# A change to a kernel

A Trainium2 kernel in raw Bass. Each change is traced through the code before it is run; then its result is given, and at the end why.

## The inputs

From the reference program:

~~~python
kernel_name = 'mk_gnn_ffn_d4_gnn_r8_af9ec4'
~~~

The reference program's inputs, by name, type and shape:

~~~text
x: float32 [384, 512]
src: int32 [6144]
dst: int32 [6144]
L0_gnn_Wv: float32 [512, 512]
L0_gnn_bv: float32 [512]
L0_gnn_Ww: float32 [1024, 1024]
L0_gnn_bw: float32 [1024]
L0_gnn_Wa: float32 [128, 1]
L0_gnn_ba: float32 [1]
L0_gnn_gamma: float32 [512]
L0_gnn_beta: float32 [512]
L1_gnn_W0: float32 [512, 512]
L1_gnn_b0: float32 [512]
L1_gnn_W1: float32 [512, 512]
L1_gnn_b1: float32 [512]
L1_gnn_W2: float32 [512, 512]
L1_gnn_b2: float32 [512]
L1_gnn_gn_weight: float32 [512]
L1_gnn_gn_bias: float32 [512]
L1_gnn_gn_mean_scale: float32 [512]
L1_ffn_w_up: float32 [256, 512]
L1_ffn_w_down: float32 [512, 256]
L2_gnn_W: float32 [512, 512]
L2_gnn_b: float32 [512]
L2_ffn_w_gating: float32 [512, 6]
L2_ffn_gamma: float32 [512]
L2_ffn_w1: float32 [6, 512, 256]
L2_ffn_w2: float32 [6, 256, 512]
L3_gnn_W_self: float32 [512, 512]
L3_gnn_W_neigh: float32 [512, 512]
L3_gnn_bias: float32 [512]
L3_gnn_gamma: float32 [512]
L3_gnn_beta: float32 [512]
L3_ffn_gate_w: float32 [64, 512]
L3_ffn_gate_b: float32 [64]
L3_ffn_w1: float32 [64, 512, 256]
L3_ffn_w3: float32 [64, 512, 256]
L3_ffn_w2: float32 [64, 256, 512]
~~~

## The kernel

This version passes the check below. Parts that the changes do not touch are left out, as marked.

~~~python
from contextlib import ExitStack
import concourse.bass as bass
from concourse import mybir
N = 384
D = 512
E = 6144
P = 128
NT = N // P
KD = D // P
ET = E // P
H = 8
HD = D // H
# ... lines 13 to 20 left out
EPS = 1e-5
# ... lines 22 to 28 left out
BY_PE = tuple(range(7, ET, 8))
BY_DMA = tuple(t for t in range(ET) if t not in BY_PE)
# ... lines 31 to 57 left out
AX = mybir.AxisListType.X
def build(nc, a, out):
    ctx = ExitStack()
    with ctx:
# ... lines 62 to 64 left out
        def S(name):
            if name not in sems:
                sems[name] = ctx.enter_context(nc.semaphore(name))
            return sems[name]
# ... lines 69 to 74 left out
        with nc.sbuf_tensor("R1", [P, 18432], f32) as R1:
# ... lines 76 to 78 left out
        with nc.sbuf_tensor("R2", [P, 18688], f32) as R2:
# ... lines 80 to 85 left out
        late = [sb(f"late{j}", n) for j, n in enumerate((3328, 3200, 3072))]
        cnt_s, cntI_s, wq = late[0][:, 0:NT * N], late[0][:, NT * N:2 * NT * N], late[0][:, 2304:3328].bitcast(bf16)
# ... lines 88 to 101 left out
        e_i = sb("e_i", 3 * ET, i32)
        e_f = sb("e_f", 4 * ET)
        e_h = sb("e_h", 2 * ET, f16)
# ... lines 105 to 110 left out
        x3 = x_s[:, :].rearrange("p (t d) -> p t d", t=NT)
        xn3 = xn_s[:, :].rearrange("p (t d) -> p t d", t=NT)
        xT = xT_s[:, :].rearrange("p (k n) -> p k n", k=KD)
        cnt = cnt_s[:, :].rearrange("p (t n) -> p t n", t=NT)
        cntI = cntI_s[:, :].rearrange("p (t n) -> p t n", t=NT)
        src_i, dst_i, row_i = (e_i[:, j * ET:(j + 1) * ET] for j in range(3))
        src_f, dst_f, key_f, dup_f = (e_f[:, j * ET:(j + 1) * ET] for j in range(4))
        src_h, dst_h = e_h[:, 0:ET], e_h[:, ET:2 * ET]
# ... lines 119 to 124 left out
        dup_s = R2[:, 1024:1536].bitcast(bf16)
        prod = [R2[:, 1536:2560], r1(ROW * NGD, 1024)]
        lsc = prod[0]
        ab = [R2[:, 2560 + ROW * j:2560 + ROW * j + ROW] for j in range(NT)] + [R2[:, 15384 + ROW * j:15384 + ROW * j + ROW] for j in range(NT)]
        oh_pe = R2[:, 5656:6040].bitcast(bf16).rearrange("p (s n) -> p s n", s=2)
        nodes_oh = r1(17464, 768).rearrange("p (s t e) -> p s t e", s=2, t=NT)
        ga = [r1(10240 + ROW * j, ROW) for j in range(7)] + [R2[:, 12288 + ROW * j:12288 + ROW * j + ROW] for j in range(3)]
        ga += [late[0][:, ROW * j:ROW * j + ROW] for j in range(3)] + [late[1][:, ROW * j:ROW * j + ROW] for j in range(2)]
        gd = [r1(ROW * j, ROW) for j in range(NGD)]
        mt = [r1(3072 * j, 3072).rearrange("p (n h) -> p n h", h=H) for j in range(NT)]
        mtf = [r1(3072 * j, 3072) for j in range(NT)]
        half_max = R2[:, 1024:2560]
        pT = [xT_s[:, 512 * j:512 * j + 512] for j in range(3)] + [r1(10240 + 512 * j, 512) for j in range(15)]
        wbuf = [r1(3072 * j, 3072) for j in range(5)] + [R2[:, 7680 + 3072 * j:10752 + 3072 * j] for j in range(3)] + [own[:, 0:3072] for own in late]
        w13 = [w[:, 0:2048].rearrange("p (k n) -> p k n", k=KD) for w in wbuf]
        w2e = [w[:, 2048:3072].rearrange("p (c n) -> p c n", c=2) for w in wbuf]
        L1W = R2[:, 0:6144].rearrange("p (l k n) -> p l k n", l=3, k=KD)
        F2W2 = R2[:, 0:6144].rearrange("p (e c n) -> p e c n", e=E2, c=2)
        F2W1 = R2[:, 6144:12288].rearrange("p (e k n) -> p e k n", e=E2, k=KD)
        L2W = R2[:, 12288:14336].rearrange("p (k n) -> p k n", k=KD)
        L3S = R2[:, 14336:16384].rearrange("p (k n) -> p k n", k=KD)
        L3N = R2[:, 16384:18432].rearrange("p (k n) -> p k n", k=KD)
        gateW = R2[:, 18432:18688].rearrange("p (k n) -> p k n", k=KD)
        B0 = 6144
        V = [R2[:, o:o + H * HV].rearrange("p (h c) -> p h c", c=HV) for o in (B0, B0 + H * HV, B0 + 5120)]
        wu = R2[:, B0 + 1536:B0 + 2560]
        wd = R2[:, B0 + 2560:B0 + 3584]
        bvr = R2[:, B0 + 3584:B0 + 4096]
        g0r = R2[:, B0 + 4096:B0 + 4608]
# ... lines 154 to 159 stand in the diff
        ye = R2[:, 2560:4096].rearrange("p (t d) -> p t d", t=NT)
        yr = R2[:, 4096:5632].rearrange("p (t d) -> p t d", t=NT)
        xws = WK[:, 0:1536].rearrange("p (t d) -> p t d", t=NT)
        gT = WK[:, 1536:3072].rearrange("p (k n) -> p k n", k=KD)
        y6 = R2[:, 12288:13824].rearrange("p (t d) -> p t d", t=NT)
        ye7 = R2[:, 4096:5632].rearrange("p (t d) -> p t d", t=NT)
        hid = [WK[:, 768 * j:768 * j + 768].rearrange("p (c n) -> p c n", c=2) for j in range(2)]
        xg = [R2[:, D * j:D * j + D] for j in range(NXG)]
        xeT = [R2[:, 2048 + D * j:2048 + D * j + D].rearrange("p (k n) -> p k n", k=KD) for j in range(2)]
        act = [R2[:, 3072 + F3 * j:3072 + F3 * j + F3] for j in range(2)]
        hmid = [R2[:, 3584 + F3 * j:3584 + F3 * j + F3] for j in range(2)]
        hT = [R2[:, 4096 + F3 * j:4096 + F3 * j + F3].rearrange("p (c n) -> p c n", c=2) for j in range(2)]
        y_part = [[RESULTS[:, D * (2 * j + c):D * (2 * j + c) + D] for c in range(2)] for j in range(2)]
        spread = [SPREAD[:, N * j:N * j + N] for j in range(NSM)]
        rest_y, rest_oh = R2[:, 4608:5120], R2[:, 5120:5120 + N]
        slot_oh = [R2[:, 16896 + N // 2 * j:16896 + N // 2 * (j + 1)].bitcast(bf16).rearrange("p (t n) -> p t n", t=NT) for j in range(NOH)]
        first_oh = xg[0][:, 0:N].rearrange("p (t n) -> p t n", t=NT)
        b2r, b3r, g3r, be3r = (rows[:, D * j:D * j + D] for j in range(4))
        bcol = [cols[:, KD * j:KD * j + KD] for j in range(7)]
        xq = WK[:, 0:768].bitcast(bf16).rearrange("p (t d) -> p t d", t=NT)
        xqT = WK[:, 768:1536].bitcast(bf16).rearrange("p (k n) -> p k n", k=KD)
        hb = WK[:, 1536:2304].rearrange("p (t f) -> p t f", t=NT)
        hq = WK[:, 2304:2688].bitcast(bf16).rearrange("p (t f) -> p t f", t=NT)
        hqT = WK[:, 2688:3072].bitcast(bf16).rearrange("p (c n) -> p c n", c=2)
        hr, hd = (xT_s[:, 768 * j:768 * j + 768].rearrange("p (t f) -> p t f", t=NT) for j in range(2))
        wuq = wq[:, 0:1024].rearrange("p (k n) -> p k n", k=KD)
        wdq = wq[:, 1024:2048].rearrange("p (c n) -> p c n", c=2)
        wg_s = sb("wg_s", KD * E2)
        wg = wg_s[:, :].rearrange("p (k n) -> p k n", k=KD)
# ... lines 189 to 211 left out
        pb = [ctx.enter_context(nc.psum_tensor(f"bank{j}", [P, 512], f32)) for j in range(8)]
# ... lines 213 to 226 left out
        def V_(name, n):
            if name not in small:
                small[name] = sm[:, used[0]:used[0] + n]
                used[0] += n
                assert used[0] <= 1536
            return small[name]
# ... lines 233 to 235 left out
        def rest(eng, one_expert, before=None, after=None):
# ... lines 237 to 248 left out
        def _(sp):
            ww = a["L0_Ww"].rearrange("(c p) n -> p c n", p=P)
            sp.dma_start(x3[:, 0], xin[0:P, :]).then_inc(S("x_loaded0"), 16)
            sp.dma_start(Ww[:, 0:4, 0:D], ww[:, 0:4, 0:D]).then_inc(S("Ww_loaded_src0"), 16)
            sp.dma_start(x3[:, 1:NT], xin[P:N, :].rearrange(tiles, p=P)).then_inc(S("x_loaded1"), 16)
# ... lines 254 to 267 left out
            sp.dma_start(Wv, a["L0_Wv"].rearrange(chunks, p=P)).then_inc(S("value_bit_loaded"), 16)
            for row, name in ((bvr, "L0_bv"), (g0r, "L0_gamma"), (b0r, "L0_beta")):
                sp.dma_start(row, a[name].partition_broadcast(P)).then_inc(S("value_bit_loaded"), 16)
            sp.dma_start(wu.rearrange("p (k n) -> p k n", k=KD), a["L1_wu"].rearrange(chunks, p=P)).then_inc(S("value_bit_loaded"), 16)
            sp.dma_start(wd.rearrange("p (k n) -> p k n", k=2), a["L1_wd"].rearrange(chunks, p=P)).then_inc(S("value_bit_loaded"), 16)
# ... lines 273 to 280 left out
            for j in range(2):
                sp.wait_ge(S(f"scores_stored{j}"), 8 * ET)
# ... lines 283 to 287 left out
            for j, name in enumerate(("L2_b", "L3_bias", "L3_gamma", "L3_beta")):
# ... lines 289 to 314 left out
            for t in range(NT):
                sp.wait_ge(S("xn_ready"), nth("8", t + 1))
                own = tok_tab[0:2 * P, :].rearrange("(p c) d -> p c d", c=2)[:, 0, :] if t == 0 else tok_tab[P + P * t:2 * P + P * t, :]
                sp.dma_start(own, xn3[:, t]).then_inc(S("tokens_stored"), 16)
# ... lines 319 to 343 left out
            for t in range(NT):
                sp.wait_ge(S("x_ready"), NT * 7 + t + 1)
                sp.dma_start(out[P * t:P * t + P, :], x3[:, t]).then_inc(S("out_stored"), 16)
            sp.wait_ge(S("out_stored"), 16 * NT)
        @block.gpsimd
        def _(pool):
# ... lines 350 to 373 left out
            for c, value in enumerate((TOK, N * K3, 0, 0)):
# ... lines 375 to 408 left out
            def scatter_score(t):
                pool.wait_ge(S("w_ready"), t + 1)
# ... lines 411 to 434 left out
            while scattered < ET:
# ... lines 436 to 478 left out
        def _(pe):
            def transposes(norm, t, src=xn3):
# ... lines 481 to 526 left out
            def turn_onehots(t):
                i = BY_PE.index(t)
                pe.wait_ge(S("pe_onehot_ready"), i + 1)
                if i:
                    pe.wait_ge(S("w_ready"), BY_PE[i - 1] + 1)
# ... lines 532 to 542 left out
                        pe.wait_ge(S("V_ready"), i)
                b, s = share // NT, share % NT
                own = nodes_oh[:, b, s, :]
                for half in range(2):
                    last = pe.matmul(pb[3 + half][:, :], own, ab[share][:, D * half:D * half + D], start=(share == 0), stop=(share == 2 * NT - 1))
                last = pe.matmul(pb[5][:, 400:400 + H], own, ab[share][:, 2 * D:ROW], start=(share == 0), stop=(share == 2 * NT - 1), skip_group_check=True)
                if share == 2 * NT - 1:
                    last.then_inc(S("edge_rows_psum"), 1)
            def project_v(v):
                pe.wait_ge(S("value_bit_loaded"), 96)
                pe.wait_ge(S("prod_ready"), BY_PE[v] + 1)
                project(v, 4, xT, Wv).then_inc(S("V_psum"), 1)
            pe.wait_ge(S("src_half_ready"), 2 * NT)
            pe.wait_ge(S("dst_half_ready"), 2 * NT)
            for e in range(ET):
                own = oh_pe if e in BY_PE else oh[:, e % 2]
                if e not in BY_PE:
                    pe.wait_ge(S("onehot_ready"), e + 1)
                for s in range(NT):
                    last = pe.matmul(pb[s][:, 0:N], own[:, 0, P * s:P * s + P], own[:, 1, :],
                                     start=(e == 0), stop=(e == ET - 1), skip_group_check=True)
                last.then_inc(S("onehot_used"), 1)
                if e % 4 == 3 and DUP_EARLY <= (e + 1) // 4 < ET // 4:
                    keys((e + 1) // 4)
                ahead = [t for t in BY_PE if 0 <= t - e <= LEAD]
                if ahead:
                    if ahead[0] - e == LEAD:
                        turn_onehots(ahead[0])
                    for share in SHARES.get(ahead[0] - e, ()):
# ... lines 572 to 585 stand in the diff
                pe.wait_ge(S("shifted_ready"), NT * i + c + 1)
                for half in range(2):
                    u = 2 * (NT * i + c) + half
                    if u >= 2:
                        pe.wait_ge(S("probs_ready"), u - 1)
                    for j in range(4):
                        last = pe.transpose(pb[u % 2][:, P * j:P * j + P], mt[i][:, P * c:P * c + P, 4 * half + j], ident[:, :])
                    last.then_inc(S("scoresT_psum"), 1)
            def attend(i, c):
                pe.wait_ge(S("probs_ready"), 2 * (NT * i + c) + 2)
                if i == NT - 1 and c == 0:
                    pe.wait_ge(S("half_sc_ready"), 1)
                for h in range(H):
                    last = pe.matmul(pb[2 + 2 * i + h // 4][:, HV * (h % 4):HV * (h % 4) + HV], pT[2 * (NT * i + c) + h // 4][:, P * (h % 4):P * (h % 4) + P],
                                     V[c][:, h, :], start=(c == 0 and h % 4 == 0), stop=(c == NT - 1), skip_group_check=True)
                if c == NT - 1:
                    last.then_inc(S("attended_psum"), 1)
            for i in range(NT):
                for c in range(NT):
                    transpose_scores(i, c)
# ... lines 606 to 611 stand in the diff
                transposes("3", t).then_inc(S("xT_psum"), 1)
            for l in range(3):
                pe.wait_ge(S(f"L1W{l}_loaded"), 16)
                if l == 0:
                    for t in range(NT):
                        pe.wait_ge(S("xT_ready"), nth("3", t + 1))
                        project(t, 3 + t, xT, L1W[:, l]).then_inc(S("hw_psum"), 1)
                else:
                    for k in range(KD):
                        pe.wait_ge(S("hT_ready"), KD * (l - 1) + k + 1)
                        for t in range(NT):
                            last = pe.matmul(pb[3 + t][:, :], xT[:, k, P * t:P * t + P], L1W[:, l, k, :], start=(k == 0), stop=(k == KD - 1))
                            if k == KD - 1:
                                last.then_inc(S("hw_psum"), 1)
                for k in range(KD):
                    for s in range(NT):
                        if k == 0:
                            pe.wait_ge(S("hw1_ready" if s == 1 else "hw_ready"), l + 1 if s == 1 else 2 * l + 1 + s // 2)
                        last = pe.matmul(pb[(0, 1, 2, 6)[k]][:, 0:N], xws[:, s, P * k:P * k + P], cntI[:, s, :],
                                         start=(s == 0), stop=(s == NT - 1))
                    last.then_inc(S("agg_psum"), 1)
            for t in range(NT):
                for k in range(KD):
                    pe.matmul(pb[3 + t][:, P * k:P * k + P], ident[:, :], x3[:, t, P * k:P * k + P], start=(k == 0), stop=False, skip_group_check=True)
            for k in range(KD):
                pe.wait_ge(S("hT_ready"), 2 * KD + k + 1)
                for t in range(NT):
                    last = pe.matmul(pb[3 + t][:, P * k:P * k + P], xT[:, k, P * t:P * t + P], ident[:, :], start=False, stop=True, skip_group_check=True)
                    if k == KD - 1:
                        last.then_inc(S("h_out_psum"), 1)
            keep_busy(6, 16)
            for t in range(NT):
                pe.wait_ge(S("bitq_ready"), t + 1)
                for k in range(KD):
                    last = pe.transpose(pb[t][:, P * k:P * k + P], xn3[:, t, P * k:P * k + P], ident[:, :])
# ... lines 647 to 674 left out
            for t in range(NT):
                for s in range(NT):
                    if t == 0:
                        pe.wait_ge(S("hw5_ready"), s + 1)
                    last = pe.matmul(pb[t][:, :], cntI[:, s, P * t:P * t + P], xws[:, s, :], start=(s == 0), stop=(s == NT - 1))
# ... lines 680 to 741 left out
            for k in range(KD):
                for s in range(NT):
                    last = pe.matmul(pb[3 + k][:, 0:N], xn3[:, s, P * k:P * k + P], cnt[:, s, :], start=(s == 0), stop=(s == NT - 1))
# ... lines 745 to 785 left out
            def pick_first_tokens():
                pe.wait_ge(S("first_onehot"), 2 * NT)
                for k in range(KD):
                    for t in range(NT):
                        last = pe.matmul(pb[3][:, P * k:P * k + P], xn3[:, t, P * k:P * k + P], first_oh[:, t, :], start=(t == 0), stop=(t == NT - 1))
# ... lines 791 to 826 left out
            def combine_last():
                i = NTILE - 1
                pe.wait_ge(S("spread_ready"), NTILE)
                for c, part in enumerate(("y_high_ready", "y_low_ready")):
# ... lines 831 to 897 left out
        def _(act_):
            def copy_T(norm, t):
                act_.wait_ge(S("xT_psum"), nth(norm, t + 1))
                act_.activation(xT[:, :, P * t:P * t + P], pb[t][:, :].rearrange("p (k n) -> p k n", k=KD), ACT.Copy).then_inc(S("xT_ready"), 1)
            rooted = [0]
            def roots(*values):
                rooted[0] += 1
                act_.wait_ge(S("root_asked"), rooted[0])
                for n_, (o, v, plus) in enumerate(values):
                    last = act_.activation(o, v, ACT.Sqrt, bias=plus)
                    if n_ < len(values) - 1:
                        last.then_inc(S("early_roots"), 1)
                if len(values) > 1:
                    act_.wait_ge(S("early_roots"), len(values) - 1)
                last.then_inc(S("root_ready"), 1)
            def row_root(t):
                roots((V_("rstd", 3)[:, t:t + 1], V_("mv", 6)[:, 2 * t + 1:2 * t + 2], LN_EPS))
            def row_roots():
                for t in range(NT):
                    row_root(t)
            row_root(0)
            copy_T("1", 0)
            row_root(1)
            row_root(2)
            for t in range(NT):
                for half in range(2):
                    act_.wait_ge(S("src_rows_psum"), 2 * t + half + 1)
                    act_.activation(ab[t][:, D * half:D * half + D], pb[3 + half][:, :], ACT.Copy).then_inc(S("src_half_ready"), 1)
                    if t == 0:
                        copy_T("1", half + 1)
            def turn_back(i):
                act_.wait_ge(S("pe_onehot_turned"), i + 1)
                act_.activation(r1(17464, 768), pbh[5][:, 0:2 * N], ACT.Copy).then_inc(S("nodes_onehot"), 1)
            for t in range(ET):
                if t + LEAD in BY_PE:
                    turn_back(BY_PE.index(t + LEAD))
                act_.wait_ge(S("prod_ready"), t + 1)
# ... lines 935 to 940 stand in the diff
            for t in range(NT):
                act_.wait_ge(S("ymin_ready"), t + 1)
                act_.activation(ye[:, t], ye[:, t], ACT.Exp).then_inc(S("yexp_ready"), 1)
            dv = V_("dis", 3), V_("dinv", 3), dinv_bc[:, :]
            roots(*((v, v, 1.0) for v in dv))
            row_roots()
            row_roots()
            act_.wait_ge(S("half_sc_ready"), 2)
            for t in range(NT):
                act_.activation(x3[:, t, :], x3[:, t, :], ACT.Identity, scale=V_("rstd_1", 3)[:, t:t + 1], bias=V_("nmr", 3)[:, t:t + 1]).then_inc(S("shifter_added"), 1)
            row_roots()
            for t in range(NT):
                copy_T("3", t)
            for l in range(3):
                act_.wait_ge(S("hw_psum"), NT * l + 2)
                act_.activation(xws[:, 1, :], pb[4][:, :], ACT.Copy, scale=V_("dinv", 3)[:, 1:2]).then_inc(S("hw1_ready"), 1)
                for k in range(KD):
                    act_.wait_ge(S("scaled_ready"), KD * l + k + 1)
                    act_.activation(gT[:, k, :], gT[:, k, :], ACT.Relu, bias=bcol[l][:, k:k + 1],
                                    accum_out=V_("gsum", 4)[:, k:k + 1]).then_inc(S("relu_ready"), 1)
                    act_.wait_ge(S("shift_ready"), KD * l + k + 1)
                    act_.activation(sq_scr[:, :], gT[:, k, :], ACT.Square, bias=V_("nshift", 4)[:, k:k + 1],
                                    accum_out=V_("gsq", 4)[:, k:k + 1]).then_inc(S("square_ready"), 1)
                    act_.wait_ge(S("square_ready"), KD * l + k + 1)
                    act_.activation(V_("gmul", 4)[:, k:k + 1], V_("gsq", 4)[:, k:k + 1], ACT.Sqrt, scale=1.0 / N,
                                    bias=EPS).then_inc(S("graph_root_ready"), 1)
            def take_convolved(t):
                act_.wait_ge(S("h_out_psum"), t + 1)
                act_.activation(x3[:, t, :], pb[3 + t][:, :], ACT.Copy).then_inc(S("x_ready"), 1)
# ... lines 970 to 973 left out
            for t in range(2):
                act_.wait_ge(S("bit_scale_ready"), t + 1)
                act_.activation(xn3[:, t, :], xn3[:, t, :], ACT.Identity, scale=V_("xsc", 3)[:, t:t + 1], bias=more).then_inc(S("bitq_ready"), 1)
            for t in range(NT):
                act_.wait_ge(S("bitT_psum"), t + 1)
                act_.activation(xqT[:, :, P * t:P * t + P], pb[t][:, :].rearrange("p (k n) -> p k n", k=KD), ACT.Identity, bias=less).then_inc(S("bitT_ready"), 1)
# ... lines 980 to 983 left out
            for t in range(NT):
                act_.activation(xws[:, t, :], b2r, ACT.Copy, scale=V_("dis", 3)[:, t:t + 1]).then_inc(S("bias5_ready"), 1)
            for t in range(2):
                act_.wait_ge(S("bit_scaled"), t + 1)
                act_.activation(hb[:, t, :], hb[:, t, :], ACT.Identity, bias=more).then_inc(S("bitq_ready"), 1)
            for t in range(NT):
                act_.wait_ge(S("bitT_psum"), NT + t + 1)
                act_.activation(hqT[:, :, P * t:P * t + P], pb[t][:, 0:256].rearrange("p (k n) -> p k n", k=2), ACT.Identity, bias=less).then_inc(S("bitT_ready"), 1)
# ... lines 992 to 998 left out
            for t in (0, 2):
                act_.wait_ge(S("xT_psum"), nth("6b", t + 1))
                act_.wait_ge(S("gate6_psum"), 1)
                for k in range(KD):
                    last = act_.activation(xT[:, k, P * t:P * t + P], pb[t][:, P * k:P * k + P], ACT.Copy, scale=bcol[6][:, k:k + 1])
                last.then_inc(S("xT_ready"), 1)
            act_.wait_ge(S("gate6_raw6_ready"), 1 + 1)
            for t in range(NT):
                act_.activation(V_("ex6", 24)[:, 8 * t:8 * t + E2], V_("raw6", 24)[:, 8 * t:8 * t + E2], ACT.Exp,
                                bias=V_("nm6", 3)[:, t:t + 1], accum_out=V_("es6", 3)[:, t:t + 1]).then_inc(S("ex6_ready"), 1)
# ... lines 1009 to 1033 left out
            act_.activation(xeT[0], pb[3][:, :].rearrange("p (k n) -> p k n", k=KD), ACT.Copy).then_inc(S("xeT_ready"), 1)
            def copy_hT(i):
# ... lines 1036 to 1038 left out
                act_.activation(hT[i % 2], pb[6][:, 0:F3].rearrange("p (c n) -> p c n", c=2), ACT.Copy).then_inc(S("hT8_ready"), 1)
# ... lines 1040 to 1044 left out
            def evacuate(i):
# ... lines 1046 to 1048 left out
                act_.activation(y_part[i % 2][0], pb[7][:, :], ACT.Copy, scale=slot_f[:, 2 * i + 1:2 * i + 2]).then_inc(S("y_high_ready"), 1)
# ... lines 1050 to 1056 left out
            def evacuate_rest(act_, s, e, nth_):
                act_.wait_ge(S("rest_psum"), nth_ * 4 - 3)
                act_.activation(xeT[0], pb[3][:, :].rearrange("p (k n) -> p k n", k=KD), ACT.Copy).then_inc(S("rest_evacuated"), 1)
# ... lines 1060 to 1062 left out
                act_.activation(hT[0], pb[6][:, 0:F3].rearrange("p (c n) -> p c n", c=2), ACT.Copy).then_inc(S("rest_evacuated"), 1)
                act_.wait_ge(S("rest_psum"), nth_ * 4)
                act_.activation(rest_y, pb[7][:, :], ACT.Copy).then_inc(S("rest_evacuated"), 1)
            rest(act_, evacuate_rest)
        @block.vector
        def _(dve):
            issued = [0]
            def go(ins):
                issued[0] += 1
                return ins.then_inc(S("dve_step"), 1)
            def settle():
                dve.wait_ge(S("dve_step"), issued[0])
            def one(ins):
                go(ins)
                settle()
# ... lines 1078 to 1084 left out
            def roots(ins):
                asked[0] += 1
                ins.then_inc(S("root_asked"), 1)
                settle()
# ... lines 1089 to 1096 left out
            def add_norm(scr):
                def add(t):
                    settle_but(0)
                    stt(x3[:, t, :], scr[:, t, :], rstd[:, t:t + 1], x3[:, t, :], ALU.mult, ALU.add).then_inc(S("x_ready"), 1)
                return add
            def layernorm(src, dst, norm=None, produce=None, produced=None, part=slice(0, D)):
# ... lines 1103 to 1113 left out
                for step in range(NT + 1):
# ... lines 1115 to 1118 left out
                    if t >= 0:
                        settle_but(1 if step < NT else 0)
                        ins = ts(dst[:, t, part], src[:, t, part], mv[:, t, 0:1], rstd[:, t:t + 1], ALU.subtract, ALU.mult)
# ... lines 1122 to 1125 left out
                if norm is None:
                    settle()
# ... lines 1128 to 1133 left out
            def tile_norm(dst, src, t):
                dve.wait_ge(S("root_ready"), asked[0])
                one(dve.reciprocal(rstd[:, t:t + 1], rstd[:, t:t + 1]))
                ts(dst[:, t, :], src[:, t, :], mv[:, t, 0:1], rstd[:, t:t + 1], ALU.subtract, ALU.mult).then_inc(S("xn_ready"), 1)
            for t in range(NT):
                dve.wait_ge(S(f"x_loaded{min(t, 1)}"), 16)
                tile_root(x3[:, t, :], t)
                tile_norm(xn3, x3, t)
# ... lines 1142 to 1147 left out
            settle()
# ... lines 1149 to 1153 left out
            settle()
            dve.engine_nop().then_inc(S("edge_idx_ready"), 1)
# ... lines 1156 to 1159 left out
            settle()
            heads = "p (h c) -> p h c"
            waL3 = bc(waL[:, None, :], [P, H // 2, P])
            def linear_part(row, half, ready, bias=None):
# ... lines 1164 to 1166 left out
                if bias is None:
                    ins = dve.tensor_reduce(share, own, AX, ALU.add)
                else:
                    one(dve.tensor_reduce(share, own, AX, ALU.add))
                    ins = ts(share, share, bias, None, ALU.add)
                ins.then_inc(ready, 1)
            dup_scr, dup0_f = dup_s, V_("dup0_f", ET // 4)
            def seek_duplicates(g):
                t = 4 * g
                dve.wait_ge(S("key_psum"), g + 1)
                keys = pb[6 + g % 2]
                if g:
                    stt(dup_scr[:, P:2 * P], pb[7 - g % 2][:, 3 * P:4 * P], key_f[:, t:t + 1], ones,
                        ALU.is_equal, ALU.mult, accum_out=dup0_f[:, g:g + 1]).then_inc(S("dup_used"), 1)
                for j in range(4):
                    e = t + j
                    lo = P * (j - 1) if j else 0
                    go(stt(dup_scr[:, 256 * j:256 * j + P * (j + 1) - lo], keys[:, lo:P * (j + 1)], key_f[:, e:e + 1],
                           before_s[:, 0:2 * P] if j else tri, ALU.is_equal, ALU.mult, accum_out=dup_f[:, e:e + 1]))
                if g:
                    dve.wait_ge(S("dup_used"), 2 * g)
                    settle()
                    go(tt(dup_f[:, t:t + 1], dup_f[:, t:t + 1], dup0_f[:, g:g + 1], ALU.add))
                settle()
                stt(row_i[:, t:t + 4], dup_f[:, t:t + 4], 262144.0, key_f[:, t:t + 4], ALU.mult, ALU.add).then_inc(S("dup_used"), 1)
                dve.wait_ge(S("dup_used"), 2 * g + 1)
            for t in range(NT):
                for half in range(2):
                    dve.wait_ge(S("src_half_ready"), 2 * t + half + 1)
                    linear_part(ab[t], half, S("src_rows_ready"))
                    if t == 1:
                        seek_duplicates(half)
            for t in range(NT):
                dve.wait_ge(S("Ww_loaded_dst"), 32)
                for half in range(2):
                    dve.wait_ge(S("dst_rows_psum"), 2 * t + half + 1)
# ... lines 1203 to 1209 stand in the diff
                dve.wait_ge(S("heads_summed"), H * (t + 1))
                share = pb[5][:, 400:400 + H] if t in BY_PE else ga[BY_DMA.index(t) % NGF][:, 2 * D:ROW]
                tt(w_e3[:, t, :], w_e3[:, t, :], share, ALU.add).then_inc(S("w_ready"), 1)
            def onehots_for(o, t, ready):
                go(ts(o[:, 0, :], iota_h[:, :], src_f[:, t:t + 1], None, ALU.is_equal))
                ts(o[:, 1, :], iota_h[:, :], dst_f[:, t:t + 1], None, ALU.is_equal).then_inc(ready, 1)
            for t in range(ET):
                if t >= 2:
                    dve.wait_ge(S("onehot_used"), t - 1)
                if t in BY_PE:
                    dve.engine_nop().then_inc(S("onehot_ready"), 1)
                else:
                    onehots_for(oh[:, t % 2], t, S("onehot_ready"))
                if t + LEAD in BY_PE:
                    i = BY_PE.index(t + LEAD)
                    if i:
                        dve.wait_ge(S("onehot_used"), BY_PE[i - 1] + 1)
                    onehots_for(oh_pe, t + LEAD, S("pe_onehot_ready"))
                settle()
                if t % 4 == 0 and t // 4 >= DUP_EARLY:
                    seek_duplicates(t // 4)
                if t % 8 == 1 and 1 <= t // 8 < 1 + NT:
                    v = t // 8 - 1
                    dve.wait_ge(S("value_bit_loaded"), 96)
                    dve.wait_ge(S("V_psum"), v + 1)
                    go(dve.tensor_copy(V[v][:, :, HD], ones[:, 0:H]))
                    tt(V[v][:, :, 0:HD], pb[4][:, :].rearrange(heads, h=H), bvr.rearrange(heads, h=H), ALU.add).then_inc(S("V_ready"), 1)
                if t >= 2:
                    dve.wait_ge(S("heads_summed"), H * (t - 1))
                waR3 = bc(waR[:, None, :], [P, H, P])
                if t >= 2:
                    add_linear(t - 2)
                if t in BY_PE:
                    dve.wait_ge(S("edge_rows_psum"), BY_PE.index(t) + 1)
                    for half, ready in enumerate(("rows_added", "prod_ready")):
                        stt(prod[t % 2][:, D * half:D * half + D].rearrange(heads, h=H // 2), pb[3 + half][:, :].rearrange(heads, h=H // 2), 0.0,
                            waR3[:, 0:H // 2], ALU.max, ALU.mult).then_inc(S(ready), 1)
                else:
                    u = BY_DMA.index(t)
                    j = u % NGF
                    if u == 0:
                        dve.wait_ge(S("first_src_rows"), 16 * NEARLY)
                    if u == NEARLY:
                        dve.wait_ge(S("next_src_rows"), 16 * (NGF - NEARLY))
                    dve.wait_ge(S(f"edge_rows{u % NGD}"), 16 * sum(1 if e < NGF else 2 for e in range(u % NGD, u + 1, NGD)))
                    tt(ga[j], ga[j], gd[u % NGD], ALU.add).then_inc(S("rows_added"), 1)
                    dve.wait_ge(S("rows_added"), t + 1)
                    stt(prod[t % 2].rearrange(heads, h=H), ga[j][:, 0:2 * D].rearrange(heads, h=H), 0.0, waR3,
# ... lines 1258 to 1281 stand in the diff
                m = nmax[:, H * i:H * i + H]
                if i == 0:
                    dve.wait_ge(S("half_back"), 16)
                    one(tt(half_max[:, 0:768], mtf[i][:, 0:768], mtf[i][:, 768:1536], ALU.max))
                    one(tt(half_max[:, 0:384], half_max[:, 0:384], half_max[:, 384:768], ALU.max))
                    dve.wait_ge(S("read_back0"), 16)
                    one(tt(half_max[:, 768:1536], mtf[i][:, 1536:2304], mtf[i][:, 2304:3072], ALU.max))
                    one(tt(half_max[:, 384:768], half_max[:, 768:1152], half_max[:, 1152:1536], ALU.max))
                    widths = (384, 192)
                else:
                    dve.wait_ge(S(f"read_back{i}"), 16)
                    one(tt(half_max, mtf[i][:, 0:1536], mtf[i][:, 1536:3072], ALU.max))
                    widths = (768, 384, 192)
                for w in widths:
                    one(tt(half_max[:, 0:w], half_max[:, 0:w], half_max[:, w:2 * w], ALU.max))
                one(dve.tensor_reduce(m, half_max[:, 0:192].rearrange("p (n h) -> p h n", h=H), AX, ALU.max))
                one(ts(m, m, NEG_FLOOR, -1.0, ALU.max, ALU.mult))
                for c in range(NT):
                    part = mt[i][:, P * c:P * c + P, :]
                    tt(part, part, bc(m[:, None, :], [P, P, H]), ALU.add).then_inc(S("shifted_ready"), 1)
            row_max(0)
            dve.wait_ge(S("deg_neigh_psum"), 1)
            go(dve.tensor_copy(dis, outdeg))
            go(dve.tensor_copy(dinv, pb[6][:, 0:3]))
            asked[0] += 1
            dve.tensor_copy(dinv_bc[:, :], pb[7][:, 0:N]).then_inc(S("root_asked"), 1)
            go(ts(rdeg_bc[:, :], pb[7][:, 0:N], 1.0, None, ALU.max))
            go(ts(wsc, pb[6][:, 8:10], 1.0 / (D * F1), EPS, ALU.mult, ALU.max))
            settle()
            go(ts(half_sc[:, 0:2], wsc, 0.5, None, ALU.mult))
            ts(half_sc[:, 2:4], wsc, -0.5, None, ALU.mult).then_inc(S("half_sc_ready"), 1)
# ... lines 1313 to 1318 stand in the diff
                for j in range(2):
                    go(ts(rs[:, H * t + 4 * j:H * t + 4 * j + 4], own[j][:, :, HD], 1e-30, None, ALU.max))
                settle()
                one(dve.reciprocal(rs[:, H * t:H * t + H], rs[:, H * t:H * t + H]))
                for j in range(2):
                    go(tt(y0[:, t, 256 * j:256 * j + 256].rearrange("p (h c) -> p h c", c=HD), own[j][:, :, 0:HD],
                          bc(rs[:, H * t + 4 * j:H * t + 4 * j + 4, None], [P, 4, HD]), ALU.mult))
                settle()
                ts(ye[:, t, :], y0[:, t, :], 0.0, None, ALU.min).then_inc(S("ymin_ready"), 1)
                go(stt(yr[:, t, :], y0[:, t, :], 0.0, xn3[:, t, :], ALU.max, ALU.add))
            def add_elu(t):
                dve.wait_ge(S("yexp_ready"), t + 1)
                one(tt(y0[:, t, :], ye[:, t, :], yr[:, t, :], ALU.add))
                one(dve.bn_stats(st[:, t, :], y0[:, t, :]))
                aggregate(t)
                dve.wait_ge(S("root_asked"), asked[0])
                go(stt(yr[:, t, :], y0[:, t, :], mv[:, t, 0:1], g0r, ALU.subtract, ALU.mult))
            take_attended(0)
            take_attended(1)
            add_elu(0)
            take_attended(2)
            add_elu(1)
            add_elu(2)
            dve.wait_ge(S("root_ready"), asked[0])
            go(dve.reciprocal(rstd, rstd))
            go(dve.reciprocal(dis, dis))
            go(dve.reciprocal(dinv, dinv))
            layernorm(x3, xn3, produce=add_norm(yr), produced=x_tile_ready(0), part=slice(0, 112))
            first = V_("first", 144).rearrange("p (t c) -> p t c", t=NT)
# ... lines 1348 to 1350 left out
            go(stt(first, xn3[:, :, 64:112], 0.5, bc(fall48[:, None, :], [P, NT, 48]), ALU.is_gt, ALU.mult))
            go(ts(mark, xn3[:, :, 0], 0.5, None, ALU.is_gt))
            go(ts(flags[:, :, 1:3], xn3[:, :, 39:41], 0.5, None, ALU.is_gt))
            go(ts(V_("rstd_1", 3), rstd, 1.0, None, ALU.add))
            settle()
            far = V_("far", 9)
            go(dve.tensor_reduce(far, V_("first", 144).rearrange("p (c i) -> p c i", i=16), AX, ALU.max))
            stt(V_("nmr", 3), mv[:, :, 0], -1.0, rstd, ALU.mult, ALU.mult).then_inc(S("half_sc_ready"), 1)
            go(tt(both, shl, shr, ALU.mult))
            settle()
# ... lines 1361 to 1363 left out
            go(tt(shr, shr, both, ALU.subtract))
            settle()
# ... lines 1366 to 1370 left out
            settle()
            go(ts(val, ii[:, :, 1], 4, None, ALU.logical_shift_left))
            go(tt(amp, shl, shr, ALU.add))
            settle()
            go(tt(val, val, ii[:, :, 0], ALU.bitwise_or))
            go(ts(amp, amp, 2.0, None, ALU.mult))
            settle()
            go(tt(left, val, ii[:, :, 2], ALU.logical_shift_left))
            go(tt(right, val, ii[:, :, 2], ALU.logical_shift_right))
            settle()
# ... lines 1381 to 1383 left out
            settle()
            go(dve.tensor_copy(leftf, left))
            go(tt(rightf, rightf, shr, ALU.mult))
            settle()
# ... lines 1388 to 1391 left out
            settle()
# ... lines 1393 to 1395 left out
            settle()
# ... lines 1397 to 1399 left out
            settle()
            dve.wait_ge(S("shifter_added"), NT)
            tt(x3[:, :, 128:160], x3[:, :, 128:160], first[:, :, 0:32], ALU.add).then_inc(S("x_ready"), NT)
            dve.wait_ge(S("x_ready"), NT * 1 + NT)
            layernorm(x3, xn3, "3")
# ... lines 1405 to 1420 left out
            def quantise_weights(j, w):
# ... lines 1422 to 1424 left out
                one(tt(q, q, low, ALU.subtract))
                dve.engine_nop().then_inc(S("wq_ready"), 1)
            quantise_weights(0, wu)
            for l in range(3):
                for t in (0, 2):
                    dve.wait_ge(S("hw_psum"), NT * l + t + 1)
                    ts(xws[:, t, :], pb[3 + t][:, :], dinv[:, t:t + 1], None, ALU.mult).then_inc(S("hw_ready"), 1)
                    if l == 0 and t == 0:
                        quantise_weights(1, wd)
# ... lines 1434 to 1442 left out
            def quantised_scale(t):
                m, scale = amax[:, t:t + 1], xsc[:, t:t + 1]
                one(dve.tensor_reduce(m, xn3[:, t, :], AX, ALU.max, apply_absolute_value=True))
                one(ts(m, m, EPS, 1.0 / 127.0, ALU.max, ALU.mult))
                return dve.reciprocal(scale, m)
            def convolved_norm(t):
# ... lines 1449 to 1451 left out
                one(ts(xn3[:, t, :], x3[:, t, :], mv[:, t, 0:1], rstd[:, t:t + 1], ALU.subtract, ALU.mult))
# ... lines 1453 to 1460 left out
            settle()
# ... lines 1462 to 1469 left out
            ts(xn3[:, 2, :], xn3[:, 2, :], xsc[:, 2:3], ROUND, ALU.mult, ALU.add).then_inc(S("bitq_ready"), 1)
            ts(isc, amax, wsc[:, 0:1], None, ALU.mult).then_inc(S("bit_scale_ready"), 1)
            for t in range(NT):
                dve.wait_ge(S("bit_hidden"), t + 1)
                one(ts(hb[:, t, :], hb[:, t, :], 127.0, ROUND, ALU.min, ALU.add))
                go(dve.tensor_reduce(amax2[:, t:t + 1], hb[:, t, :], AX, ALU.max))
            settle()
            one(ts(amax2, amax2, ROUND, EPS, ALU.subtract, ALU.max))
            one(dve.reciprocal(hsc, amax2))
            one(ts(hsc, hsc, 127.0, None, ALU.mult))
            for t in range(2):
                ts(hb[:, t, :], hb[:, t, :], ROUND, hsc[:, t:t + 1], ALU.subtract, ALU.mult).then_inc(S("bit_scaled"), 1)
            one(ts(hb[:, 2, :], hb[:, 2, :], ROUND, hsc[:, 2:3], ALU.subtract, ALU.mult))
# ... lines 1483 to 1486 left out
            def add_bit_linear(t):
                dve.wait_ge(S("bit_psum"), NT + t + 1)
                stt(x3[:, t, :], pb[3 + t][:, :], isc[:, t:t + 1], x3[:, t, :], ALU.mult, ALU.add).then_inc(S("x_ready"), 1)
            layernorm(x3, xn3, "5", add_bit_linear, x_tile_ready(3))
# ... lines 1491 to 1494 left out
            def add_graph5(t):
                dve.wait_ge(S("graph5_psum"), NT + t + 1)
                one(ts(xn3[:, t, :], pb[t][:, :], dis[:, t:t + 1], 0.0, ALU.mult, ALU.max))
                tt(x3[:, t, :], x3[:, t, :], xn3[:, t, :], ALU.add).then_inc(S("x_ready"), 1)
            layernorm(x3, xn3, "6", add_graph5, x_tile_ready(4))
            layernorm(xn3, y6, "6b")
# ... lines 1501 to 1512 left out
            one(dve.tensor_reduce(nm6, raw6.rearrange(t8_, t=NT)[:, :, 0:E2], AX, ALU.max, negate=True))
            dve.engine_nop().then_inc(S("gate6_raw6_ready"), 1)
# ... lines 1515 to 1517 left out
            for t in range(NT):
# ... lines 1519 to 1527 left out
                settle()
                one(ts(gm6[:, 8 * t:8 * t + 8], iota64[:, 0:8], idx[:, t:t + 1], den6[:, t:t + 1], ALU.is_equal, ALU.mult))
            def add_expert6(e, t):
# ... lines 1531 to 1534 left out
                stt(x3[:, t, :], pb[(3, 4, 5, 7)[j % 4]][:, :], gm6[:, 8 * t + e:8 * t + e + 1], x3[:, t, :],
# ... lines 1536 to 1539 left out
            for t in range(NT):
                add_expert6(E2 - 1, t)
                dve.wait_ge(S("out6_used"), NT * (E2 - 1) + t + 1)
                tile_root(x3[:, t, :], t)
                tile_norm(xn3, x3, t)
            dve.wait_ge(S("xn_ready"), nth("7", NT))
            dve.engine_nop().then_inc(S("x_ready"), NT)
            for t in range(NT):
                go(tt(x3[:, t, :], x3[:, t, :], be3r, ALU.add))
# ... lines 1549 to 1551 left out
            for t in range(NT):
# ... lines 1553 to 1556 left out
                go(stt(ye7[:, t, :], y6[:, t, :], mv[:, t, 0:1], g3r, ALU.subtract, ALU.mult))
                dve.wait_ge(S("root_ready"), asked[0])
                one(dve.reciprocal(rstd[:, t:t + 1], rstd[:, t:t + 1]))
                stt(x3[:, t, :], ye7[:, t, :], rstd[:, t:t + 1], x3[:, t, :], ALU.mult, ALU.add).then_inc(S("x_ready"), 1)
                dve.wait_ge(S("x_ready"), NT * 6 + t + 1)
                tile_root(x3[:, t, :], t)
                tile_norm(xn3, x3, t)
# ... lines 1564 to 1569 left out
            settle()
# ... lines 1571 to 1580 left out
            one(dve.tensor_reduce(rank, beats.rearrange("p (c m) -> p c m", m=G3), AX, ALU.add))
            one(ts(rank, rank, float(TOPG), 1e30, ALU.is_ge, ALU.mult))
            grp = "p (g m) -> p g m"
            one(tt(WK[:, 704:896].rearrange(grp, m=8), b2.rearrange(grp, m=8), bc(rank[:, :, None], [P, NT * G3, 8]), ALU.subtract))
# ... lines 1585 to 1587 left out
            settle()
            for t in range(NT):
                go(dve.match_replace(replaced[:, t, :], top8[:, 8 * t:8 * t + 8], masked[:, t, :], NEG))
            settle()
# ... lines 1592 to 1596 left out
            settle()
# ... lines 1598 to 1606 left out
            def take_slots(i):
# ... lines 1608 to 1611 left out
                dve.tensor_reduce(slot_f[:, 2 * i + 1:2 * i + 2], v[:, 1:4], AX, ALU.add).then_inc(S("slot_ready"), 1)
# ... lines 1613 to 1627 left out
            def split_result(i):
                dve.wait_ge(S("y_high_ready"), i + 1)
                stt(y_part[i % 2][1], pb[7][:, :], slot_f[:, 2 * i + 1:2 * i + 2], y_part[i % 2][0].bitcast(f32), ALU.mult, ALU.subtract).then_inc(S("y_low_ready"), 1)
            over, rank_a, rank_b = V_("over", E3), V_("rank_a", E3), V_("rank_b", E3)
            scr8 = R2[:, 17664:17664 + NOV * E3].rearrange("p (j e) -> p j e", j=NOV)
            mine = R2[:, 17664 + NOV * E3:17664 + 2 * NOV * E3].rearrange("p (j e) -> p j e", j=NOV)
            over_f, over_w = V_("over_f", NOV), V_("over_w", NOV)
            def rank_overfull():
# ... lines 1636 to 1642 left out
                one(tt(rank_b, rank_a, over, ALU.subtract))
            def choose_overfull():
# ... lines 1645 to 1647 left out
                one(dve.tensor_reduce(over_f, scr8, AX, ALU.add))
# ... lines 1649 to 1652 left out
                settle()
                one(tt(V_("beyond", E3), rank_a, V_("far_over", E3), ALU.max))
                one(tt(V_("beyond", E3), V_("beyond", E3), load_s[:, :], ALU.mult))
                one(dve.tensor_reduce(V_("most", 1), V_("beyond", E3), AX, ALU.max))
                dve.tensor_copy(most[:, :], V_("most", 1)).then_inc(S("over_ready"), 1)
            def place_overfull(t):
                one(tt(scr8, mine, bc(place1[:, t, None, :], [P, NOV, E3]), ALU.mult))
                one(dve.tensor_reduce(over_place3[:, t, :], scr8, AX, ALU.add))
                one(tt(scr8, mine, bc(selw[:, t, None, :], [P, NOV, E3]), ALU.mult))
                one(dve.tensor_reduce(over_w, scr8, AX, ALU.add))
                one(dve.tensor_copy(over_tw4[:, t, :, 1], over_w))
                one(tt(over_w, over_w, over_tw4[:, t, :, 1], ALU.subtract))
                one(dve.tensor_copy(over_tw4[:, t, :, 2], over_w))
                one(tt(over_tw4[:, t, :, 3], over_w, over_tw4[:, t, :, 2], ALU.subtract))
# ... lines 1667 to 1680 left out
            one(dve.tensor_reduce(wsum, selw, AX, ALU.add))
# ... lines 1682 to 1684 left out
            settle()
# ... lines 1686 to 1689 left out
            one(tt(w_left, selw[:, :, :], tok_w4[:, :, :, 1], ALU.subtract))
            one(dve.tensor_copy(tok_w4[:, :, :, 2], w_left))
            tt(tok_w4[:, :, :, 3], w_left, tok_w4[:, :, :, 2], ALU.subtract).then_inc(S("place_used"), 1)
            for t in range(NT):
                go(dve.max_index(smi[:, 8 * t:8 * t + 8], top8[:, 8 * t:8 * t + 8], masked[:, t, :]))
            settle()
# ... lines 1696 to 1701 left out
            dve.tensor_reduce(slot_f[:, 1:2], pb[6][:, F3 + 1:F3 + 4], AX, ALU.add).then_inc(S("slot_ready"), 2)
            dve.tensor_reduce(slot_f[:, 3:4], pb[6][:, F3 + 4:F3 + 7], AX, ALU.add).then_inc(S("slot_ready"), 3)
            dve.tensor_reduce(slot_f[:, 5:6], pb[6][:, F3 + 8:F3 + 11], AX, ALU.add).then_inc(S("slot_ready"), 3)
# ... lines 1705 to 1723 left out
            def find_picks():
# ... lines 1725 to 1733 left out
                settle()
                one(ts(place[:, :, :], place[:, :, :], -float(E3), None, ALU.add))
                one(tt(place[:, :, :], place[:, :, :], mine[:, 0:NT, :], ALU.add))
                for t in range(NT):
                    for k in range(K3):
                        c = K3 * t + k
                        go(stt(scr8[:, k, :], iota64[:, :], idx8f[:, c:c + 1], place[:, t, :], ALU.is_equal, ALU.mult, accum_out=pick_row_f[:, c:c + 1]))
                        go(stt(mine[:, k, :], iota64[:, :], idx8f[:, c:c + 1], selw[:, t, :], ALU.is_equal, ALU.mult, accum_out=recf[:, t, k, 2:3]))
                    settle()
# ... lines 1743 to 1754 left out
            for t in range(NT):
                dve.wait_ge(S("combined"), NTILE + t)
                tt(x3[:, t, :], x3[:, t, :], pb[t][:, :], ALU.add).then_inc(S("x_ready"), 1)
# ... lines 1758 to 1789 left out
~~~

## The check

Each version is built for the chip and then run in the instruction-level simulator with its race detector on. The run must end, and the outputs must be finite and agree with the reference within bounds. A version can fail by a data race, a semaphore race, a deadlock, NaN or inf, wrong values, a read of memory that it has not written, or a refusal by the build. The simulator fills memory that was never written with NaN and refuses most reads of bytes that still belong to an earlier tile.

## Change 1, to the kernel above

~~~diff
--- before.py
+++ after.py
@@ -154,6 +154,7 @@
         b0r = R2[:, B0 + 4608:B0 + 5120]
         bwr = R2[:, B0 + 5120:B0 + 6144]
         oh = R2[:, 0:768].bitcast(bf16).rearrange("p (b s n) -> p b s n", b=2, s=2)
+        abs_scr = [R2[:, 2560 + 512 * j:3072 + 512 * j].bitcast(bf16) for j in range(2)]
         war = R2[:, 768:896]
         bar = R2[:, 896:897]
         y0 = R2[:, 1024:2560].rearrange("p (t d) -> p t d", t=NT)
@@ -572,14 +573,14 @@
                         take_rows(ahead[0], share)
                 elif e // 8 in range(1, 1 + NT):
                     project_v(e // 8 - 1)
-            pe.wait_ge(S("cnt_ready"), 1)
+            pe.wait_ge(S("cnt_ready"), NT)
             pe.wait_ge(S("dup_used"), 2 * (ET // 4) - 1)
             for t in range(NT):
                 for s in range(NT):
                     pe.matmul(pb[6][:, t:t + 1], cnt[:, s, P * t:P * t + P], ones[:, 0:1], start=(s == 0), stop=(s == NT - 1))
             for s in range(NT):
                 pe.matmul(pb[7][:, 0:N], ones[:, :], cnt[:, s, :], start=(s == 0), stop=(s == NT - 1))
-            pe.wait_ge(S("cnt_ready"), 3)
+            pe.wait_ge(S("cnt_ready"), 2 * NT + 3)
             pe.matmul(pb[6][:, 8:10], ones[:, :], V_("wabs", 2), start=True, stop=True).then_inc(S("deg_neigh_psum"), 1)
             pe.wait_ge(S("V_ready"), NT)
             def transpose_scores(i, c):
@@ -606,6 +607,7 @@
                     if c:
                         attend(i, c - 1)
                 attend(i, NT - 1)
+            pe.wait_ge(S("cnt_ready"), 3 * NT + 3)
             pe.wait_ge(S("shifter_added"), NT)
             keep_busy(7, 14)
             for t in range(NT):
@@ -935,6 +937,17 @@
                 for h in range(H):
                     own = prod[t % 2][:, P * h:P * h + P]
                     act_.activation(own, own, ACT.Copy, accum_out=w_e3[:, t, h:h + 1]).then_inc(S("heads_summed"), 1)
+            act_.wait_ge(S("onehot_used"), ET)
+            act_.wait_ge(S("w_ready"), ET)
+            for s in range(NT):
+                act_.activation(cnt[:, s, :], pb[s][:, 0:N], ACT.Copy, accum_out=V_("outdeg", 3)[:, s:s + 1]).then_inc(S("cnt_ready"), 1)
+            for s in range(NT):
+                act_.activation(cntI[:, s, :], pb[s][:, 0:N], ACT.Copy).then_inc(S("cnt_ready"), 1)
+            act_.wait_ge(S("value_bit_loaded"), 96)
+            for j, w in enumerate((wu, wd)):
+                act_.activation(abs_scr[j], w, ACT.Abs, accum_out=V_("wabs", 2)[:, j:j + 1]).then_inc(S("cnt_ready"), 1)
+            for t in range(NT):
+                act_.activation(xn3[:, t, :], xn3[:, t, :], ACT.Copy, bias=-1.0).then_inc(S("cnt_ready"), 1)
             for u in range(2 * NT * NT):
                 act_.wait_ge(S("scoresT_psum"), u + 1)
                 act_.activation(pT[u], pb[u % 2][:, :], ACT.Exp).then_inc(S("probs_ready"), 1)
@@ -1203,7 +1216,6 @@
                     tt(ab[NT + t][:, D * half:D * half + D], pb[(5, 0)[half]][:, :], bwr[:, D * half:D * half + D], ALU.add).then_inc(S("dst_half_ready"), 1)
                     dve.wait_ge(S("dst_half_ready"), 2 * t + half + 1)
                     linear_part(ab[NT + t], half, S("dst_rows_ready"), bar)
-            wabs = V_("wabs", 2)
             for g in range(DUP_TABLE, DUP_EARLY):
                 seek_duplicates(g)
             def add_linear(t):
@@ -1258,24 +1270,15 @@
                         ALU.max, ALU.mult).then_inc(S("prod_ready"), 1)
             add_linear(ET - 2)
             add_linear(ET - 1)
-            dve.wait_ge(S("onehot_used"), ET)
-            for s in range(NT):
-                go(dve.tensor_copy(cnt[:, s, :], pb[s][:, 0:N]))
-            settle()
-            go(dve.tensor_copy(cntI_s[:, :], cnt_s[:, :]))
             outdeg = V_("outdeg", 3)
-            go(dve.tensor_reduce(outdeg, cnt, AX, ALU.add))
-            settle()
+            dve.wait_ge(S("value_bit_loaded"), 96)
+            for t in range(NT):
+                go(tt(x3[:, t, :], x3[:, t, :], b0r, ALU.add))
+            dve.wait_ge(S("cnt_ready"), 2 * NT)
             for s in range(NT):
                 go(tt(cntI[:, s, P * s:P * s + P], cntI[:, s, P * s:P * s + P], ident[:, :], ALU.add))
             settle()
             dve.engine_nop().then_inc(S("cnt_ready"), 1)
-            for t in range(NT):
-                go(ts(xn3[:, t, :], xn3[:, t, :], 1.0, None, ALU.subtract))
-                go(tt(x3[:, t, :], x3[:, t, :], b0r, ALU.add))
-            dve.wait_ge(S("value_bit_loaded"), 96)
-            dve.tensor_reduce(wabs[:, 0:1], wu, AX, ALU.add, apply_absolute_value=True).then_inc(S("cnt_ready"), 1)
-            dve.tensor_reduce(wabs[:, 1:2], wd, AX, ALU.add, apply_absolute_value=True).then_inc(S("cnt_ready"), 1)
             nmax = V_("nmax", 24)
             dis, dinv, wsc, half_sc = V_("dis", 3), V_("dinv", 3), V_("wsc", 2), V_("half_sc", 4)
             def row_max(i):
@@ -1313,6 +1316,7 @@
             row_max(1)
             row_max(2)
             rs = V_("rs", 24)
+            dve.wait_ge(S("cnt_ready"), 3 * NT + 3)
             def take_attended(t):
                 dve.wait_ge(S("attended_psum"), t + 1)
                 own = [pb[2 + 2 * t + j][:, 0:4 * HV].rearrange("p (h c) -> p h c", c=HV) for j in range(2)]
~~~

### Trace

1. The hunks in order.
 - Names: `abs_scr[0]` is R2[2560:3072] and `abs_scr[1]` is R2[3072:3584], each viewed as 1024 bf16.
 - PE: the first `cnt_ready` wait goes from 1 to 3, the second from 3 to 9.
 - PE: a new wait for 12 follows the attention loop.
 - ACT: after the edge loop it waits `onehot_used` 48 and `w_ready` 48. It then issues three cnt copies with `outdeg`, three cntI copies, two Abs sums into `wabs` and three subtractions on xn3. Each increments `cnt_ready`, 11 in all.
 - DVE: the `wabs` name goes.
 - DVE: copies, reductions and the xn3 subtraction go. The b0r additions move up, there is a wait for 6, the diagonal additions, and a nop that increments `cnt_ready`.
 - DVE: a wait for 12 precedes `take_attended`.

2. Does `abs_scr` overlap live data? It lies in `ab[0]`, where ROW is 1032 (2 * D plus H). The PE reads `ab` in `take_rows`, and the last share for edge 47 increments `edge_rows_psum`. DVE waits for that before edge 47's product, and `add_linear(47)` gives `w_ready` 48. ACT waits for 48, so those reads are over. The next printed user is `ye` at R2[2560:4096], written in `take_attended` after `cnt_ready` reaches 12. Both directions are ordered.

3. Are the cnt writes safe? cnt occupies late[0][0:1152] and cntI occupies late[0][1152:2304], which also hold `ga` slots 10 to 12. Their gathers were waited for by DVE before use. Their last DVE reads, the share operand in `add_linear` included, come before `w_ready` 48. ACT's wait covers these. Banks 0 to 2 are complete at `onehot_used` 48.

4. PSUM banks. After `cnt_ready` 3 the PE writes banks 6 and 7 while ACT still reads 0 to 2 for cntI, so the banks differ. `transpose_scores` overwrites banks 0 and 1 only after the wait for 9. ACT supplies at most 11 increments and DVE one, and DVE's one needs 6 first. A count of 9 therefore implies at least 8 from ACT, which includes all six bank reads. This closes.

5. Operands. Abs reads fp32 wu and wd, [P, 1024] each, into 1024 bf16 elements. The sum is taken from the fp32 results, as the Trainium skill's "ScalarE activation tables: per-element evaluation and per-set limits" says, so the bf16 scratch does not round it. `value_bit_loaded` 96 covers both loads. Copy with an immediate bias of -1.0 gives xn - 1. Outdegree sums are small integers, exact in fp32. `V_("outdeg", 3)` and `V_("wabs", 2)` resolve by name to one slice whichever block asks first.

6. Now the increments of `cnt_ready`, one by one. ACT: cnt copies give 1, 2, 3 and cntI copies give 4, 5, 6. Nothing else can contribute below 6, since DVE stands at `dve.wait_ge(S("cnt_ready"), 2 * NT)`. The PE's wait for 3 and DVE's wait for 6 are each met by one set.

7. Past 6 two engines increment. ACT continues with wabs 0, wabs 1, xn3 tile 0, xn3 tile 1 and xn3 tile 2, waiting only for `value_bit_loaded`. DVE issues three diagonal additions, settles, and its nop increments once. Is there an edge between the nop and ACT's subtractions? ACT has no wait on `dve_step` or on a higher `cnt_ready` there. DVE has no wait between 6 and its nop either. None is printed, so the two streams are unordered.

8. What can meet `pe.wait_ge(S("cnt_ready"), 2 * NT + 3)`, that is 9?
 - Schedule one: six copies, the nop, two Abs sums. This is the intended 9.
 - Schedule two: DVE is late, and six copies, two Abs sums and xn3 tile 0 give 9 with the nop still missing.
 
 Before the change the nop and both reductions were DVE's, so 3 had one meaning. Now different increments can meet the wait, and the nop's increment is unordered with it.

9. Does the ambiguity damage data? The matmul on bank 6 reads `wabs`. In schedule two ACT has done both sums, and in schedule one as well. cntI's diagonal is first needed in the graph layers, after the PE's wait for 12, which is the total 11 + 1. Hence values stay right on both schedules, and the fault is in the semaphore itself.

10. The waits for 12. The PE's and DVE's need every increment, so they have one meaning. They cover xn3 for `yr` and the `ye` overlap. The b0r additions now follow `value_bit_loaded` 96 and are settled before the nop.

11. Deadlock? `w_ready` 48 needs `heads_summed` 384, which ACT issues before it waits. DVE's wait for 6 needs only the ACT copies. ACT's eleven instructions precede its Exp loop and never wait on the PE's transposes. No cycle appears.

12. Weighing. Lines 237 to 478 are not fully printed, so an extra user of these buffers in them cannot be judged. In what is printed, data, banks, operands and progress hold. The one fault is the PE's wait for 9, which DVE's nop or ACT's first xn3 increment can complete. With the race detector on, the forecast is a semaphore race at `cnt_ready`, although the numbers would come out right.

Verdict before the run: it fails with a semaphore race (chance of passing: 14 in 100).

### Result

The version failed with a semaphore race.

~~~text
SemaphoreRace: PE (I-2074) waits for semaphore $193 cnt_ready >= 9, which can be met by Activation (I-5088) (incremented it to 4), Activation (I-5089) (incremented it to 5), Activation (I-5090) (incremented it to 6), Activation (I-5092) (incremented it to 7), Activation (I-5093) (incremented it to 8), Activation (I-5094) (incremented it to 9) and also by Activation (I-5088) (incremented it to 4), Activation (I-5089) (incremented it to 5), Activation (I-5090) (incremented it to 6), Activation (I-5092) (incremented it to 7), Activation (I-5093) (incremented it to 8), DVE (I-6606) (incremented it to 12): on hardware the wait may pass after either.
~~~

## Trying a fix

Step 8 found it. The message's PE wait for 9 is `2 * NT + 3`; I-5094 is ACT's subtraction on xn3 tile 0, and DVE's I-6606 is the nop. The nop can go, since `hw_ready` follows the settled diagonal additions.

~~~diff
--- before.py
+++ after.py
@@ -581,5 +581,5 @@
             for s in range(NT):
                 pe.matmul(pb[7][:, 0:N], ones[:, :], cnt[:, s, :], start=(s == 0), stop=(s == NT - 1))
-            pe.wait_ge(S("cnt_ready"), 2 * NT + 3)
+            pe.wait_ge(S("cnt_ready"), 2 * NT + 2)
             pe.matmul(pb[6][:, 8:10], ones[:, :], V_("wabs", 2), start=True, stop=True).then_inc(S("deg_neigh_psum"), 1)
             pe.wait_ge(S("V_ready"), NT)
@@ -608,5 +608,5 @@
                         attend(i, c - 1)
                 attend(i, NT - 1)
-            pe.wait_ge(S("cnt_ready"), 3 * NT + 3)
+            pe.wait_ge(S("cnt_ready"), 3 * NT + 2)
             pe.wait_ge(S("shifter_added"), NT)
             keep_busy(7, 14)
@@ -1279,5 +1279,4 @@
                 go(tt(cntI[:, s, P * s:P * s + P], cntI[:, s, P * s:P * s + P], ident[:, :], ALU.add))
             settle()
-            dve.engine_nop().then_inc(S("cnt_ready"), 1)
             nmax = V_("nmax", 24)
             dis, dinv, wsc, half_sc = V_("dis", 3), V_("dinv", 3), V_("wsc", 2), V_("half_sc", 4)
@@ -1317,5 +1316,5 @@
             row_max(2)
             rs = V_("rs", 24)
-            dve.wait_ge(S("cnt_ready"), 3 * NT + 3)
+            dve.wait_ge(S("cnt_ready"), 3 * NT + 2)
             def take_attended(t):
                 dve.wait_ge(S("attended_psum"), t + 1)
~~~

Only ACT now increments `cnt_ready`, 11 times in its order, so 3, 6, 8 and 11 each have one meaning. Eight covers the bank reads and both `wabs` sums; 11 covers xn3. PE first reads cntI after `hw_ready`, which DVE raises after settling the diagonal. No semaphore is added and every count is reachable. A left-out wait for 12, or a buffer conflict that the first fault hid, is the remaining risk; a pass is likely. Chance of passing: 85 in 100.

The patched version passed the check.

The run confirms that with ACT alone incrementing `cnt_ready` the check passes; the patched version was not run on a chip. The patch cures the fault and keeps all the work that the change moved to ACT. It gives up only the nop, and `settle()` before `nmax` stays. PE's wait for 11 adds no order, because ACT raises `shifter_added` after its eleven increments.

## Why change 1 failed

The rule behind the message is that one wait must not be met by different sets of increments. Where every increment adds 1, as here, an increment that the wait does not count is safe only when it is ordered after the wait or after the increments that the wait counted. Before the change DVE gave all three increments of `cnt_ready` in its own order, so each count had one meaning.

On a chip the failing version would likely take no harm from this. DVE adds at most one, so 9 implies at least eight from ACT, whose queue the Trainium skill's page "PSUM — Partial Sum Buffer" calls strict FIFO. Both `wabs` sums and all bank reads are then done, and xn3 and the diagonal are guarded by the waits for 12. Not run on a chip.

The trace in hindsight. Step 8 decided it, with steps 6 and 7 supplying the counts. It found both sets that the message lists.

Step 7 is false where it says "DVE has no wait between 6 and its nop either": `settle()` there waits on `dve_step`. That wait concerns DVE's own instructions, so the missing edge to ACT stands.

Step 2's closing of the scratch overlap looked at printed users only. `L1W` also covers those bytes and its loads are left out, as are the gathers behind step 3. The pass of the patched version, which keeps `abs_scr` and the ACT copies, settles those doubts for the simulator. It shows step 11's absence of deadlock for the waits as patched, with 8 and 11 in place of 9 and 12. For the waits for 12 the evidence is the message, in which the nop brings the count to 12.

To carry over. When work that increments one semaphore is split between two engines, list for each wait value every mix of unordered increments that can reach it. An intermediate count is sound only if a single set can meet it, even where all the mixes leave the data right.
